# General edge path selected for every input, and zeroing of the layer-1 accumulation tables moved to a stage of its own

A Trainium2 kernel in raw Bass, reviewed for correctness before it was run.

## The reference

~~~python
import numpy as np
import jax
import jax.numpy as jnp
def _softmax(x, axis=-1):
    return jax.nn.softmax(x, axis=axis)
def _gelu(x):
    return jax.nn.gelu(x, approximate=True)
def _silu(x):
    return jax.nn.silu(x)
def _sigmoid(x):
    return jax.nn.sigmoid(x)
def _layernorm(x, axis=-1, eps=1e-05):
    m = jnp.mean(x, axis=axis, keepdims=True)
    v = jnp.var(x, axis=axis, keepdims=True)
    return (x - m) / jnp.sqrt(v + eps)
def _scatter_add(tgt, idx, src, axis=0):
    return tgt.at[idx].add(src)
def _segment_sum(src, seg, n):
    return jax.ops.segment_sum(src, seg, n)
kernel_name = 'mk_gnn_resnorm_d2_gnn_r8_2c115c'
def setup_inputs(seed: int=0):
    np.random.seed(seed)
    _w = jnp.asarray
    def _rec_inputs():
        import jax
        import jax.numpy as jnp
        _gk = jax.random.key(seed)
        x = -0.0007083 + 1.001 * jax.random.normal(jax.random.fold_in(_gk, 1), (12500, 48), jnp.float32)
        _s = jax.random.randint(jax.random.fold_in(_gk, 2), (200000,), 0, 12500, jnp.int32)
        _d = jax.random.randint(jax.random.fold_in(_gk, 3), (200000,), 0, 12500, jnp.int32)
        _loop = jnp.arange(12500, dtype=jnp.int32)
        src = jnp.concatenate([_s, _d, _loop])
        dst = jnp.concatenate([_d, _s, _loop])
        _o = jnp.argsort(dst, stable=True)
        src = src[_o]
        dst = dst[_o]
        edge_attr_40 = jax.random.uniform(jax.random.fold_in(_gk, 13), (412500, 40), jnp.float32, 0.0, 1)
        edge_type_8 = jax.random.randint(jax.random.fold_in(_gk, 15), (412500,), 0, 8, jnp.int32)
        edge_weight = jax.random.uniform(jax.random.fold_in(_gk, 16), (412500,), jnp.float32, 0.0, 6.99999)
        edge_weight1 = jax.random.uniform(jax.random.fold_in(_gk, 17), (412500, 1), jnp.float32, 0.0, 1)
        node_type_119 = jax.random.randint(jax.random.fold_in(_gk, 18), (12500,), 0, 119, jnp.int32)
        node_vec = jax.random.uniform(jax.random.fold_in(_gk, 19), (12500,), jnp.float32, 0.0, 1.49999)
        return (x, src, dst, edge_attr_40, edge_type_8, edge_weight, edge_weight1, node_type_119, node_vec)
    x, src, dst, edge_attr_40, edge_type_8, edge_weight, edge_weight1, node_type_119, node_vec = _rec_inputs()
    def _L0_gnn_setup():
        import jax, jax.numpy as jnp
        import numpy as np
        CUTOFF = 6.0
        LN_EPS = 1e-05
        key = jax.random.key(seed)
        ks = jax.random.split(key, 16)
        N, E, H, R, NEL, G = (6250, 100000, 48, 40, 119, 32)
        inp = {'h': jax.random.normal(ks[0], (N, H), jnp.float32), 'edge_index': jax.random.randint(ks[1], (2, E), 0, N, jnp.int64), 'edge_attr': jax.random.uniform(ks[2], (E, R), jnp.float32), 'distances': jax.random.uniform(ks[3], (E,), jnp.float32) * 7.0, 'atom_z': jax.random.randint(ks[4], (N,), 0, NEL, jnp.int64), 'node_mult': jax.random.uniform(ks[5], (N,), jnp.float32) + 0.5, 'batch': jnp.zeros((N,), jnp.int64), 'W1': jax.random.normal(ks[6], (H, R), jnp.float32) / np.sqrt(R), 'b1': jax.random.normal(ks[7], (H,), jnp.float32) * 0.01, 'W2': jax.random.normal(ks[8], (H, H), jnp.float32) / np.sqrt(H), 'b2': jax.random.normal(ks[9], (H,), jnp.float32) * 0.01, 'emb': jax.random.normal(ks[10], (NEL, G), jnp.float32) * 0.01, 'adaptW': jax.random.normal(ks[11], (G, G), jnp.float32) * 0.01, 'gamma': jnp.ones((H,), jnp.float32), 'beta': jnp.zeros((H,), jnp.float32)}
        return inp
    _L0_gnn_all = _L0_gnn_setup()
    _L0_gnn_in = {k: v for k, v in _L0_gnn_all.items() if k in ('W1', 'b1', 'W2', 'b2', 'emb', 'adaptW', 'gamma', 'beta')}
    del _L0_gnn_all
    def _L1_gnn_setup():
        import jax, jax.numpy as jnp
        import numpy as np
        N_NODES = 6250
        N_EDGES = 200000
        IN_FEAT = 48
        OUT_FEAT = 48
        NUM_RELS = 8
        key = jax.random.key(seed)
        ks = jax.random.split(key, 9)
        s1 = float(np.sqrt(2.0) * np.sqrt(6.0 / (IN_FEAT + IN_FEAT)))
        s2 = float(np.sqrt(2.0) * np.sqrt(6.0 / (IN_FEAT + OUT_FEAT)))
        return {'inputs': jax.random.normal(ks[0], (N_NODES, IN_FEAT), dtype=jnp.float32), 'norm': jax.random.uniform(ks[1], (N_EDGES, 1), dtype=jnp.float32), 'weight1': jax.random.uniform(ks[2], (NUM_RELS, IN_FEAT, IN_FEAT), jnp.float32, -s1, s1), 'weight2': jax.random.uniform(ks[3], (NUM_RELS, IN_FEAT, OUT_FEAT), jnp.float32, -s2, s2), 'bias1': jax.random.normal(ks[4], (IN_FEAT,), dtype=jnp.float32) * 0.1, 'bias2': jax.random.normal(ks[5], (OUT_FEAT,), dtype=jnp.float32) * 0.1, 'src': jax.random.randint(ks[6], (N_EDGES,), 0, N_NODES, dtype=jnp.int64) if jax.config.jax_enable_x64 else jax.random.randint(ks[6], (N_EDGES,), 0, N_NODES).astype(jnp.int32), 'dst': jax.random.randint(ks[7], (N_EDGES,), 0, N_NODES).astype(jnp.int32), 'rel_type': jax.random.randint(ks[8], (N_EDGES,), 0, NUM_RELS).astype(jnp.int32)}
    _L1_gnn_all = _L1_gnn_setup()
    _L1_gnn_in = {k: v for k, v in _L1_gnn_all.items() if k in ('weight1', 'weight2', 'bias1', 'bias2')}
    del _L1_gnn_all
    return {'x': x, 'src': src, 'dst': dst, 'edge_attr_40': edge_attr_40, 'edge_type_8': edge_type_8, 'edge_weight': edge_weight, 'edge_weight1': edge_weight1, 'node_type_119': node_type_119, 'node_vec': node_vec, 'L0_gnn_W1': _L0_gnn_in['W1'], 'L0_gnn_b1': _L0_gnn_in['b1'], 'L0_gnn_W2': _L0_gnn_in['W2'], 'L0_gnn_b2': _L0_gnn_in['b2'], 'L0_gnn_emb': _L0_gnn_in['emb'], 'L0_gnn_adaptW': _L0_gnn_in['adaptW'], 'L0_gnn_gamma': _L0_gnn_in['gamma'], 'L0_gnn_beta': _L0_gnn_in['beta'], 'L1_gnn_weight1': _L1_gnn_in['weight1'], 'L1_gnn_weight2': _L1_gnn_in['weight2'], 'L1_gnn_bias1': _L1_gnn_in['bias1'], 'L1_gnn_bias2': _L1_gnn_in['bias2']}
def reference(x, src, dst, edge_attr_40, edge_type_8, edge_weight, edge_weight1, node_type_119, node_vec, L0_gnn_W1, L0_gnn_b1, L0_gnn_W2, L0_gnn_b2, L0_gnn_emb, L0_gnn_adaptW, L0_gnn_gamma, L0_gnn_beta, L1_gnn_weight1, L1_gnn_weight2, L1_gnn_bias1, L1_gnn_bias2):
    import jax
    import jax.numpy as jnp
    def _L0_gnn_ref(h, edge_index, edge_attr, distances, atom_z, node_mult, batch, W1, b1, W2, b2, emb, adaptW, gamma, beta):
        import jax, jax.numpy as jnp
        import numpy as np
        CUTOFF = 6.0
        LN_EPS = 1e-05
        src, dst = (edge_index[0], edge_index[1])
        N = h.shape[0]
        gate = jax.nn.silu(edge_attr @ W1.T + b1) @ W2.T + b2
        ei = emb[atom_z[src]]
        ej = emb[atom_z[dst]]
        adapt_logit = jnp.sum(ei * (ej @ adaptW.T), axis=-1, keepdims=True)
        gate = gate + adapt_logit
        cw = jnp.where(distances < CUTOFF, 0.5 * (jnp.cos(jnp.pi * distances / CUTOFF) + 1.0), 0.0)
        mj = node_mult[dst]
        msg = gate * h[dst] * (cw * mj)[:, None]
        agg = jax.ops.segment_sum(msg, src, num_segments=N)
        tot = jax.ops.segment_sum(mj, src, num_segments=N)
        agg = agg / jnp.clip(tot, 1e-08, None)[:, None]
        x = h + agg
        mu = jnp.mean(x, axis=-1, keepdims=True)
        var = jnp.mean(jnp.square(x - mu), axis=-1, keepdims=True)
        return (x - mu) / jnp.sqrt(var + LN_EPS) * gamma + beta
    def _L1_gnn_ref(inputs, norm, weight1, weight2, bias1, bias2, src, dst, rel_type):
        import jax, jax.numpy as jnp
        import numpy as np
        N_NODES = 6250
        N_EDGES = 200000
        IN_FEAT = 48
        OUT_FEAT = 48
        NUM_RELS = 8
        h1 = jax.nn.relu(jnp.einsum('ni,rij->nrj', inputs, weight1) + bias1)
        h2 = jnp.einsum('nrj,rjo->nro', h1, weight2)
        msg = h2[src, rel_type] * norm
        agg = jax.ops.segment_sum(msg, dst, num_segments=inputs.shape[0])
        return jax.nn.relu(agg + bias2)
    edge_index = jnp.stack([src, dst])
    batch0 = jnp.zeros((12500,), jnp.int32)
    x = _layernorm(x + _L0_gnn_ref(x, edge_index, edge_attr_40, edge_weight, node_type_119, node_vec, batch0, L0_gnn_W1, L0_gnn_b1, L0_gnn_W2, L0_gnn_b2, L0_gnn_emb, L0_gnn_adaptW, L0_gnn_gamma, L0_gnn_beta), axis=-1)
    x = _layernorm(x + _L1_gnn_ref(x, edge_weight1, L1_gnn_weight1, L1_gnn_weight2, L1_gnn_bias1, L1_gnn_bias2, src, dst, edge_type_8), axis=-1)
    return x
_drawn_inputs = setup_inputs
def setup_inputs(seed=0):
    import zlib
    import numpy as np
    out = dict(_drawn_inputs(seed))
    spreads = {'L0_gnn_gamma': (1.0, 0.2), 'L0_gnn_beta': (0.0, 0.1)}
    factors = {'edge_attr_40': 6.344,
     'edge_weight': 5.199,
     'node_vec': 6.772,
     'L0_gnn_W1': 3.705,
     'L0_gnn_b1': 64.0,
     'L0_gnn_W2': 3.538,
     'L0_gnn_b2': 200.0,
     'L0_gnn_emb': 64.0,
     'L0_gnn_adaptW': 64.0,
     'L1_gnn_bias2': 3.002}
    for name, (base, spread) in spreads.items():
        noise = np.random.default_rng([zlib.crc32(name.encode()), seed]).standard_normal(out[name].shape)
        drawn = base * np.exp(spread * noise) if base else spread * noise
        out[name] = jnp.asarray(drawn.astype(out[name].dtype))
    for name, factor in factors.items():
        out[name] = (out[name] * factor).astype(out[name].dtype)
    return out
~~~

## The kernel before

This version passed the check below.

Parts that the change does not touch are left out, as marked.

~~~python
from contextlib import ExitStack
import concourse.bass as bass
from concourse import mybir
F32 = mybir.dt.float32
I32 = mybir.dt.int32
I16 = mybir.dt.int16
U8 = mybir.dt.uint8
BF16 = mybir.dt.bfloat16
ALU = mybir.AluOpType
ACT = mybir.ActivationFunctionType
AX = mybir.AxisListType
P = 128
N, H, E, R, Z, G, RELS = 12500, 48, 412500, 40, 119, 32, 8
TILES = 8
GE = TILES * P
NG = 4 * -(-E // (4 * GE))
NODE_TILES = 4
NS = NODE_TILES * P
STEPS = 2 * -(-(N + P) // (2 * NS))
NP = STEPS * NS
PAD_NODE = N
DUMP = NP - P
DW = H + 1 + G
PARTS = 3
WW = PARTS * DW
FG = 4
FP = NG // FG
LOW = 128
HIGH = NP // LOW
BLOCKS = NP // P
MW = H + 1
PI = 3.141592653589793
CUTOFF = 6.0
EPS = 1e-5
def wait_in_loop(eng, c, sem, value):
    eng.wait_ge(sem, value)
    eng.sem_inc(c["waits_passed"], 1)
def ways(eng, c, body):
    windowed = eng.value_load(c["sorted"][0:1, 0:1], min_val=0, max_val=1)
    with eng.If(windowed == 1):
        body(True)
# ... lines 42 to 53 left out
def prepare_edges(nc, t, c):
    with ExitStack() as ctx:
        def sb(name, shape, dt=F32):
            return ctx.enter_context(nc.sbuf_tensor("pe_" + name, shape, dt))
        def sem(name):
            return ctx.enter_context(nc.semaphore("pe_" + name))
        COLS = [P, NG, TILES]
        ROWS = [FP, FG, GE]
        zeros = sb("zeros", [P, NP // (2 * P) * MW])
        dist = sb("dist", COLS)
        inside = sb("inside", COLS)
# ... lines 65 to 77 left out
        ps_base = ctx.enter_context(nc.psum_tensor("pe_ps_base", [P, 512], F32))
        ps_bad = ctx.enter_context(nc.psum_tensor("pe_ps_bad", [1, 512], F32))
# ... lines 80 to 86 left out
        iotas = sem("iotas")
        zeroed = sem("zeroed")
        dve = sem("dve")
        dist_clamped = sem("dist_clamped")
# ... lines 91 to 99 left out
        base_all = sem("base_all")
        block = ctx.enter_context(nc.Block())
        def rows(flat):
            return flat.rearrange("(q a e) -> q a e", q=FP, a=FG)
        @block.sync
        def _(sp):
# ... lines 106 to 129 left out
            sp.wait_ge(consts_in, 16 * 9)
        @block.gpsimd
        def _(pool):
            nc.gpsimd.iota(c["iota_p"][:], pattern=[[0, 1]], base=0, channel_multiplier=1).then_inc(iotas, 1)
            nc.gpsimd.iota(c["iota_row"][:], pattern=[[1, P]], base=0, channel_multiplier=0).then_inc(iotas, 1)
            nc.gpsimd.iota(c["dump"][:], pattern=[[0, 1]], base=DUMP, channel_multiplier=1).then_inc(iotas, 1)
            pool.wait_ge(zeroed, 1)
            for k in range(TILES):
                for half in range(2):
                    pool.dma_start(t["acc0"][k].rearrange("(b p a) f -> b p (a f)", b=2, p=P)[half],
                                   zeros[:]).then_inc(c["acc0_done"][k], 16)
            for k in range(TILES):
                pool.wait_ge(c["acc0_done"][k], 32)
        @block.vector
        def _(v):
            v.memset(zeros[:], 0.0).then_inc(zeroed, 1)
            v.memset(half_pi[:], PI / 2).then_inc(dve, 1)
            v.memset(c["ones"][:], 1.0).then_inc(dve, 1)
# ... lines 148 to 156 left out
            v.tensor_scalar(c["earlier_mask"][:], c["iota_rowf"][:], c["iota_pf"][:], None, ALU.is_lt)
            v.tensor_scalar(c["ident"][:], c["iota_rowf"][:], c["iota_pf"][:], None, ALU.is_equal).then_inc(dve, 1)
            v.wait_ge(dist_in, 16)
            v.tensor_scalar(inside[:], dist[:], CUTOFF, None, ALU.is_lt).then_inc(dve, 1)
# ... lines 161 to 176 left out
            v.wait_ge(dve, 20)
            v.tensor_scalar(worst[:], worst[:], 0.0, None, ALU.is_gt).then_inc(worst_ready, 1)
            v.wait_ge(src_in, 16)
            v.tensor_copy(ids16[:, :, 0, :], row_i[1][:]).then_inc(dve, 1)
            v.tensor_scalar(row_i[0][:], row_i[1][:], 7, None, ALU.arith_shift_right).then_inc(dve, 1)
            v.wait_ge(dve, 22)
            v.tensor_copy(ids8[:, :, 0, :], row_i[0][:]).then_inc(dve, 1)
            v.wait_ge(dve, 23)
            v.tensor_scalar(row_i[0][:], row_i[1][:], LOW - 1, None, ALU.bitwise_and).then_inc(dve, 1)
            v.wait_ge(dve, 24)
            v.tensor_copy(ids8[:, :, 1, :], row_i[0][:]).then_inc(ids_ready, 1)
            v.wait_ge(cols_in, 32)
            v.tensor_copy(pack0[:, :, 0, :], col_i[0][:]).then_inc(dve, 1)
            v.scalar_tensor_tensor(col_i[1][:].rearrange("p g k -> p (g k)"), col_i[0][:].rearrange("p g k -> p (g k)"),
                                   float(RELS), col_i[1][:].rearrange("p g k -> p (g k)"), ALU.mult, ALU.add)\
             .then_inc(row_ready, 1)
            v.wait_ge(cosine, 1)
            v.tensor_scalar(dist[:], dist[:], 1.0, 0.5, ALU.add, ALU.mult).then_inc(dve, 1)
            v.wait_ge(dve, 26)
            v.tensor_tensor(pack0[:, :, 1, :], dist[:], inside[:], ALU.mult).then_inc(pack0_ready, 1)
            v.wait_ge(bad_ready, 1)
            v.tensor_scalar(c["sorted"][:], ps_bad[0:1, 0:1], 0.0, None, ALU.is_equal).then_inc(dve, 1)
            v.wait_ge(norm_in, 32)
            v.tensor_copy(base_f[:], col_i[0][0:1, :, 0]).then_inc(base_ready, 1)
            v.wait_ge(base_ready, 1)
            v.tensor_scalar(col_i[0][:], col_i[0][:], P - 1, None, ALU.bitwise_and).then_inc(dve, 1)
            v.wait_ge(dve, 28)
            v.tensor_copy(pack0[:, :, 0, :], col_i[0][:]).then_inc(pack1_ready, 1)
            v.wait_ge(base_all, 1)
            v.tensor_copy(base_i[:], ps_base[:, 0:NG]).then_inc(dve, 1)
            v.wait_ge(dve, 29)
            v.tensor_scalar(c["block"][:], base_i[0:1, :], 7, None, ALU.arith_shift_right).then_inc(dve, 1)
            v.tensor_scalar(offset_i[:], base_i[:], P - 1, None, ALU.bitwise_and).then_inc(dve, 1)
            v.wait_ge(dve, 31)
            v.tensor_scalar(c["in_first"][:], offset_i[:], c["iota_pf"][:], None, ALU.is_le).then_inc(dve, 1)
            v.tensor_scalar(c["in_next"][:], offset_i[:], c["iota_pf"][:], None, ALU.is_gt).then_inc(dve, 1)
            v.wait_ge(dve, 33)
        @block.scalar
        def _(act):
            act.wait_ge(dve, 1)
            act.wait_ge(dist_clamped, 1)
            act.activation(dist[:], dist[:], ACT.Sin, bias=half_pi[:], scale=-PI / CUTOFF).then_inc(cosine, 1)
        @block.tensor
        def _(pe):
            pe.wait_ge(worst_ready, 1)
            pe.matmul(ps_bad[0:1, 0:1], worst[:], c["ones"][0:FP, 0:1], start=True, stop=True).then_inc(bad_ready, 1)
            pe.wait_ge(base_ready, 1)
            pe.matmul(ps_base[:, 0:NG], c["ones"][0:1, :], base_f[:], start=True, stop=True).then_inc(base_all, 1)
def prepare_nodes(nc, t, c):
    with ExitStack() as ctx:
        def sb(name, shape, dt=F32):
            return ctx.enter_context(nc.sbuf_tensor("pn_" + name, shape, dt))
        def sem(name):
            return ctx.enter_context(nc.semaphore("pn_" + name))
# ... lines 231 to 241 left out
        ps_emb = ctx.enter_context(nc.psum_tensor("pn_ps_emb", [P, 512], F32))
        ps_ej = ctx.enter_context(nc.psum_tensor("pn_ps_ej", [P, 2, NODE_TILES, 512 // NODE_TILES], F32))
# ... lines 244 to 251 left out
        parts_out = [sem(f"parts_out{s}") for s in range(2)]
        block = ctx.enter_context(nc.Block())
        def load(sp, n, s):
            sp.dma_start(zrow[:, s, :], t["z"][bass.DynSlice(n * NS, NS)].partition_broadcast(P)).then_inc(nodes_in[s], 16)
# ... lines 256 to 261 left out
        def _(sp):
# ... lines 263 to 274 left out
            for s in range(2):
                sp.wait_ge(parts_out[s], STEPS // 2 * 16)
        @block.vector
        def _(v):
            v.wait_ge(emb_in, 64)
# ... lines 280 to 283 left out
            with v.Fori(0, STEPS // 2) as i:
                for s in range(2):
                    n = i * 2 + s
                    v.wait_ge(nodes_in[s], i * 32 + 32)
                    v.wait_ge(step, n * 6 + 5)
                    v.tensor_scalar(onehot[:, s, :], zrow[:, s, :], c["iota_pf"][:], None, ALU.is_equal).then_inc(onehot_ready, 1)
                    v.wait_ge(looked_up, n + 1)
                    v.tensor_copy(row[:, s, :, MW:DW], ps_ej[:, s, :, 0:G]).then_inc(step, 1)
# ... lines 292 to 307 left out
def one_of_equals(v, c, step, base, key_col, key_row, same, earlier, count, dump_off, index):
    v.tensor_tensor(same, key_row.rearrange("p (t j) -> p t j", t=TILES),
                    key_col.unsqueeze(2).broadcast_to([P, TILES, P]), ALU.is_equal).then_inc(step, 1)
    v.tensor_tensor(dump_off, c["dumpf"][:].broadcast_to([P, TILES]), key_col, ALU.subtract).then_inc(step, 1)
    v.wait_ge(step, base + 1)
# ... lines 313 to 319 left out
def layer0_edges(nc, t, c):
    with ExitStack() as ctx:
        def sb(name, shape, dt=F32):
            return ctx.enter_context(nc.sbuf_tensor("e0_" + name, shape, dt))
        def sem(name):
            return ctx.enter_context(nc.semaphore("e0_" + name))
        def ps(name, shape):
            return ctx.enter_context(nc.psum_tensor("e0_" + name, shape, F32))
        HALF = TILES // 2
# ... lines 329 to 388 left out
        step = sem("step")
        block = ctx.enter_context(nc.Block())
        acc_done = c["acc0_done"]
        def wide(x, n):
            return x.unsqueeze(2).broadcast_to([P, TILES, n])
# ... lines 394 to 410 left out
        def loads(sp, windowed):
            with sp.Fori(0, NG // 2) as i:
                for s in range(2):
                    load(sp, i, s, windowed)
        def scatters_of_all(pool, windowed):
            def gathers(i, s):
                wait_in_loop(pool, c, pack_in[s], i * 32 + 32)
                for k in range(TILES):
                    nc.gpsimd.indirect_dma_start(raw[:, s, k, :], None, t["window_rows"],
                                                 bass.IndirectOffsetOnAxis(ap=dst_col[s][:, k:k + 1], axis=0)).then_inc(gathered[s], 16)
            def scatters(i, s):
                wait_in_loop(pool, c, summed_ready, i * 2 + s + 1)
                for k in range(TILES):
                    wait_in_loop(pool, c, acc_done[k], (i * 2 + s) * 16 + 32)
                    nc.gpsimd.indirect_dma_start(t["acc0"][k], bass.IndirectOffsetOnAxis(ap=index[s][:, k:k + 1], axis=0),
                                                 summed[:, s, k, :], None, compute_op=ALU.add).then_inc(acc_done[k], 16)
            if windowed:
                with pool.Fori(0, NG // 2) as i:
# ... lines 429 to 440 left out
            for k in range(TILES):
                pool.wait_ge(acc_done[k], NG * 16 + 32)
        def turns(eng, turn):
            turn(0, 0, 0, True)
# ... lines 445 to 448 left out
        def act_all(act, windowed):
            def silu(g, s, half):
                act.wait_ge(pre_ready, g * 2 + half + 1)
                act.activation(c["silu"][0:H, s, half * 512:(half + 1) * 512], ps_pre[:], ACT.Silu,
                               bias=c["b1"][:]).then_inc(silu_ready, 1)
            def take_sum(g, s):
                act.wait_ge(sum_ready, g + 1)
                for k in range(TILES):
                    act.wait_ge(acc_done[k], g * 16 + 16)
                act.activation(index[s][:], index_f[:, s, :], ACT.Copy)
                act.activation(summed[:, s, :, :], ps_sum[:, 0:TILES * MW].rearrange("p (t f) -> p t f", t=TILES),
# ... lines 460 to 474 left out
        def pe_all(pe, windowed):
            def pre(g, s, half, first):
                if not (first and half == 0):
                    wait_in_loop(pe, c, silu_ready, g * 2 + half)
                pe.matmul(ps_pre[:], c["w1t"][:], attr[:, s, half * 512:(half + 1) * 512], start=True, stop=True)\
                  .then_inc(pre_ready, 1)
# ... lines 481 to 497 left out
            def turn(g, s, i, first):
# ... lines 499 to 505 left out
                if not first:
                    emb_of_src(g - 1, 1 - s, isinstance(g, int) and g == 1)
                wait_in_loop(pe, c, attr_in[s], i * (32 if windowed else 16) + (32 if windowed else 16))
                pre(g, s, 0, first)
                wait_in_loop(pe, c, z_masked_ready, g + 1)
# ... lines 511 to 543 left out
        def vector_all(v, windowed):
            def embeddings(g, s):
                if windowed:
                    v.wait_ge(of_dst_ready, g + 1)
                else:
                    v.tensor_tensor(of_dst[:, s, :, :], raw[:, s, :, 0:DW], raw[:, s, :, DW:2 * DW], ALU.add).then_inc(c["gather_sums"], 1)
                    v.wait_ge(c["gather_sums"], g * 2 + 1)
# ... lines 551 to 573 left out
            def turn(g, s, i, first):
                v.wait_ge(ids_in[s], i * 48 + 48)
                v.tensor_scalar(is_high[0:HIGH, :], ids8[0:HIGH, s, 0, :], c["iota_pf"][0:HIGH, :], None, ALU.is_equal).then_inc(high_ready, 1)
                v.tensor_tensor(same[:, s, :, :], ids16[:, s, 0, :].rearrange("p (t j) -> p t j", t=TILES), wide(src_early[:, s, :], P),
                                ALU.is_equal).then_inc(same_ready, 1)
                v.wait_ge(z_rows, g + 1)
                v.scalar_tensor_tensor(z_masked[:], ids8[:, s, 1, :], c["iota_pf"][:], ps_z[:], ALU.is_equal, ALU.mult)\
                 .then_inc(z_masked_ready, 1)
                v.wait_ge(same_ready, g + 1)
                v.tensor_tensor(before[:, s, :, :], same[:, s, :, :], c["after"][:].unsqueeze(1).broadcast_to([P, TILES, P]), ALU.mult)\
                 .then_inc(before_ready, 1)
                if windowed:
                    v.tensor_tensor(node_of[:], c["iota_pf"][:], ids16[:, s, 1, 0:1], ALU.add).then_inc(c["node_of_ready"], 1)
                    v.wait_ge(c["node_of_ready"], g + 1)
                    v.tensor_scalar(in_window[:, s, :], ids16[:, s, 1, :], node_of[:], None, ALU.is_equal).then_inc(window_ready, 1)
                    v.wait_ge(window_ready, g + 1)
                v.wait_ge(before_ready, g + 1)
                v.wait_ge(z_masked_ready, g + 1)
                v.sem_inc(ids_free, 1)
                if not first:
                    if isinstance(g, int):
                        j = (g - 1) // 2
                    else:
                        j = i - 1 if s == 0 else i
                    v.wait_ge(pack_in[1 - s], j * (16 if windowed else 32) + (16 if windowed else 32))
                    if not windowed:
                        v.wait_ge(gathered[1 - s], j * 128 + 128)
                    embeddings(g - 1, 1 - s)
                v.wait_ge(z_spread, g + 1)
                v.tensor_scalar(is_type[:], ps_z[0:Z, :], c["iota_pf"][0:Z, :], None, ALU.is_equal).then_inc(type_ready, 1)
                if not first:
                    message(g - 1, 1 - s, (g - 1) * 8)
            v.sem_inc(ids_free, 2)
            v.sem_inc(pack_free, 2)
            turns(v, turn)
            last_in = NG // 2 * (16 if windowed else 32)
            v.wait_ge(pack_in[1], last_in)
            if not windowed:
# ... lines 612 to 615 left out
        def _(sp):
            ways(sp, c, lambda windowed: loads(sp, windowed))
        @block.gpsimd
        def _(pool):
            ways(pool, c, lambda windowed: scatters_of_all(pool, windowed))
        @block.scalar
        def _(act):
            ways(act, c, lambda windowed: act_all(act, windowed))
        @block.tensor
        def _(pe):
            ways(pe, c, lambda windowed: pe_all(pe, windowed))
        @block.vector
        def _(v):
            ways(v, c, lambda windowed: vector_all(v, windowed))
class Steps:
    def __init__(self, sem, each):
# ... lines 632 to 637 left out
LN_STEPS = 6
# ... lines 639 to 657 left out
def layer0_nodes(nc, t, c):
    with ExitStack() as ctx:
        def sb(name, shape, dt=F32):
            return ctx.enter_context(nc.sbuf_tensor("n0_" + name, shape, dt))
        def sem(name):
            return ctx.enter_context(nc.semaphore("n0_" + name))
# ... lines 664 to 674 left out
        ps_t = ctx.enter_context(nc.psum_tensor("n0_ps_t", [H, 512], F32))
        ps_h1 = ctx.enter_context(nc.psum_tensor("n0_ps_h1", [2 * H, 2, 512], F32))
        ps_h2 = ctx.enter_context(nc.psum_tensor("n0_ps_h2", [P, NODE_TILES, 512], F32))
# ... lines 678 to 689 left out
        wb_in = sem("wb_in")
        block = ctx.enter_context(nc.Block())
        @block.sync
        def _(sp):
            with sp.Fori(0, STEPS) as i:
# ... lines 695 to 701 left out
                wait_in_loop(sp, c, nodes_out, i * 32 + 32)
        @block.vector
        def _(v):
            st = Steps(step, TILES - 1 + 4 + 2 * LN_STEPS + 3)
# ... lines 706 to 738 left out
        def _(act):
            act.wait_ge(wb_in, 1)
            for half in range(2):
                act.dma_start(c["wb"][half * H:(half + 1) * H, :, half * H:(half + 1) * H],
                              t["wb"].rearrange("(q b) i o -> b i q o", b=2)[half]).then_inc(c["wb_done"], 16)
            act.wait_ge(c["wb_done"], 32)
            with act.Fori(0, STEPS) as i:
# ... lines 746 to 750 left out
                    act.activation(h1T[:, q, :], ps_h1[:, q % 2, :], ACT.Relu, bias=c["ba"][:]).then_inc(h1_ready, 1)
        @block.tensor
        def _(pe):
            pe.wait_ge(c["wb_done"], 32)
            with pe.Fori(0, STEPS) as i:
                wait_in_loop(pe, c, x1_ready, i + 1)
                for a in range(NODE_TILES):
                    last = pe.transpose(ps_t[:, a * P:(a + 1) * P], x1[:, a, :], c["ident"][:])
                last.then_inc(x1T_in_psum, 1)
                wait_in_loop(pe, c, x1T_ready, i + 1)
                for q in range(RELS // 2):
                    if q >= 2:
                        wait_in_loop(pe, c, h1_ready, i * (RELS // 2) + q - 1)
                    pe.matmul(ps_h1[:, q % 2, :], c["wa"][:, q * 2 * H:(q + 1) * 2 * H], x1T[:], start=True, stop=True)\
                      .then_inc(h1_in_psum, 1)
                wait_in_loop(pe, c, h1_ready, i * (RELS // 2) + RELS // 2)
                for a in range(NODE_TILES):
                    for q in range(RELS // 2):
                        last = pe.matmul(ps_h2[:, a, q * 2 * H:(q + 1) * 2 * H], h1T[:, q, a * P:(a + 1) * P], c["wb"][:, q, :],
                                         start=True, stop=True)
                last.then_inc(h2_in_psum, 1)
def layer1_edges(nc, t, c):
    with ExitStack() as ctx:
        def sb(name, shape, dt=F32):
            return ctx.enter_context(nc.sbuf_tensor("e1_" + name, shape, dt))
        def sem(name):
            return ctx.enter_context(nc.semaphore("e1_" + name))
        row_col = [sb(f"row_col{s}", [P, TILES], I32) for s in range(2)]
        pack = sb("pack", [P, 2, 2, TILES])
        dst_row = sb("dst_row", [P, 2, GE], I32)
        dst_col = sb("dst_col", [P, 2, TILES], I32)
        of_src = sb("of_src", [P, 2, TILES, H])
        same = sb("same", [P, 2, TILES, P])
        earlier = sb("earlier", [P, TILES, P])
        count = sb("count", [P, TILES])
        dump_off = sb("dump_off", [P, TILES])
        index = [sb(f"index{s}", [P, TILES], I32) for s in range(2)]
        msg = sb("msg", [P, 2, TILES, H])
        summed = sb("summed", [P, 2, TILES, H])
        zeros = sb("zeros", [P, NP // (2 * P) * H])
        ps_sum = [ctx.enter_context(nc.psum_tensor(f"e1_ps_sum{s}", [P, 512], F32)) for s in range(2)]
        edges_in = [sem(f"edges_in{s}") for s in range(2)]
        slot_free = sem("slot_free")
        gathered = [sem(f"gathered{s}") for s in range(2)]
        zeroed = sem("zeroed")
        step = sem("step")
        index_ready = sem("index_ready")
        onehot_ready = sem("onehot_ready")
        msg_ready = sem("msg_ready")
        sum_ready = sem("sum_ready")
        summed_ready = sem("summed_ready")
        first_added = sem("first_added")
        next_added = sem("next_added")
        block = ctx.enter_context(nc.Block())
        acc_done = c["acc1_done"]
        def cols(name, g):
            return t[name][:, bass.DynSlice(g, 1), :].rearrange("p g k -> p (g k)")
        def loads(sp, windowed):
            with sp.Fori(0, NG // 2) as i:
                for s in range(2):
                    g = i * 2 + s
# ... lines 812 to 816 left out
                        sp.dma_start(dst_row[:, s, :],
                                     t["dst_flat"][bass.DynSlice(g * GE, GE)].partition_broadcast(P)).then_inc(edges_in[s], 16)
        def pool_all(pool, windowed):
            each = 32 if windowed else 64
            def gathers(i, s):
                wait_in_loop(pool, c, edges_in[s], i * each + each)
                for k in range(TILES):
                    nc.gpsimd.indirect_dma_start(of_src[:, s, k, :], None, t["h2"],
                                                 bass.IndirectOffsetOnAxis(ap=row_col[s][:, k:k + 1], axis=0)).then_inc(gathered[s], 16)
            def scatters(i, s):
                wait_in_loop(pool, c, index_ready, i * 2 + s + 1)
                wait_in_loop(pool, c, summed_ready, i * 2 + s + 1)
                for k in range(TILES):
                    wait_in_loop(pool, c, acc_done[k], (i * 2 + s) * 16 + 32)
                    nc.gpsimd.indirect_dma_start(t["acc1"][k], bass.IndirectOffsetOnAxis(ap=index[s][:, k:k + 1], axis=0),
                                                 summed[:, s, k, :], None, compute_op=ALU.add).then_inc(acc_done[k], 16)
            if windowed:
                with pool.Fori(0, NG // 2) as i:
                    gathers(i, 0)
                    gathers(i, 1)
                return
            pool.wait_ge(zeroed, 1)
            for k in range(TILES):
                for half in range(2):
                    pool.dma_start(t["acc1"][k].rearrange("(b p a) f -> b p (a f)", b=2, p=P)[half],
                                   zeros[:]).then_inc(acc_done[k], 16)
            gathers(0, 0)
            with pool.Fori(0, NG // 2 - 1) as i:
                gathers(i, 1)
                scatters(i, 0)
                gathers(i + 1, 0)
                scatters(i, 1)
            gathers(NG // 2 - 1, 1)
            scatters(NG // 2 - 1, 0)
            scatters(NG // 2 - 1, 1)
            for k in range(TILES):
                pool.wait_ge(acc_done[k], NG * 16 + 32)
        def act_all(act):
            with act.Fori(0, NG // 2) as i:
                for s in range(2):
                    g = i * 2 + s
                    act.wait_ge(sum_ready, g + 1)
                    for k in range(TILES):
                        act.wait_ge(acc_done[k], g * 16 + 16)
                    act.activation(summed[:, s, :, :], ps_sum[s][:, 0:TILES * H].rearrange("p (t f) -> p t f", t=TILES),
                                   ACT.Copy).then_inc(summed_ready, 1)
        def pe_all(pe, windowed):
            with pe.Fori(0, NG // 2) as i:
                for s in range(2):
                    g = i * 2 + s
                    wait_in_loop(pe, c, msg_ready, g + 1)
                    for k in range(TILES):
                        at = 0 if windowed else k * H
                        last = pe.matmul(ps_sum[s][:, at:at + H], same[:, s, k, :], msg[:, s, k, :],
                                         start=(k == 0 or not windowed), stop=(k == TILES - 1 or not windowed))
# ... lines 872 to 883 left out
        def windowed_sums(v):
            def messages(g, s, i):
                v.wait_ge(edges_in[s], i * 32 + 32)
                v.tensor_tensor(same[:, s, :, :], c["iota_rowf"][:].unsqueeze(1).broadcast_to([P, TILES, P]),
                                pack[:, s, 0, :].unsqueeze(2).broadcast_to([P, TILES, P]), ALU.is_equal).then_inc(onehot_ready, 1)
                v.wait_ge(gathered[s], i * 128 + 128)
                v.tensor_tensor(msg[:, s, :, :], of_src[:, s, :, :], pack[:, s, 1, :].unsqueeze(2).broadcast_to([P, TILES, H]),
                                ALU.mult).then_inc(onehot_ready, 1)
                v.wait_ge(onehot_ready, g * 2 + 2)
                v.sem_inc(msg_ready, 1)
                v.sem_inc(slot_free, 1)
            v.memset(c["agg"][:], 0.0).then_inc(zeroed, 1)
            v.wait_ge(zeroed, 1)
            v.sem_inc(slot_free, 2)
            messages(0, 0, 0)
            messages(1, 1, 0)
            with v.Fori(1, NG // 2) as i:
                for s in range(2):
                    add_to_blocks(v, i * 2 + (s - 2), s, block_of(v, i * 2 + (s - 2)))
                    messages(i * 2 + s, s, i)
            for s in range(2):
                add_to_blocks(v, NG - 2 + s, s, block_of(v, NG - 2 + s))
        def table_sums(v):
            v.memset(zeros[:], 0.0).then_inc(zeroed, 1)
            v.sem_inc(slot_free, 2)
            with v.Fori(0, NG // 2) as i:
                for s in range(2):
                    g = i * 2 + s
                    base = g * 5
                    v.wait_ge(edges_in[s], i * 64 + 64)
                    for k in range(TILES):
                        v.wait_ge(acc_done[k], g * 16 + 16)
                    one_of_equals(v, c, step, base, dst_col[:, s, :], dst_row[:, s, :], same[:, s, :, :], earlier[:], count[:],
                                  dump_off[:], index[s][:]).then_inc(index_ready, 1)
                    v.wait_ge(gathered[s], i * 128 + 128)
                    v.tensor_tensor(msg[:, s, :, :], of_src[:, s, :, :], pack[:, s, 1, :].unsqueeze(2).broadcast_to([P, TILES, H]),
                                    ALU.mult).then_inc(msg_ready, 1)
                    v.wait_ge(index_ready, g + 1)
                    v.wait_ge(msg_ready, g + 1)
                    v.sem_inc(slot_free, 1)
        @block.sync
        def _(sp):
            ways(sp, c, lambda windowed: loads(sp, windowed))
        @block.gpsimd
        def _(pool):
            ways(pool, c, lambda windowed: pool_all(pool, windowed))
        @block.scalar
        def _(act):
            ways(act, c, lambda windowed: None if windowed else act_all(act))
        @block.tensor
        def _(pe):
            ways(pe, c, lambda windowed: pe_all(pe, windowed))
        @block.vector
        def _(v):
            ways(v, c, lambda windowed: windowed_sums(v) if windowed else table_sums(v))
def collect_tables(nc, t, c):
    with ExitStack() as ctx:
        acc = ctx.enter_context(nc.sbuf_tensor("ct_acc", [P, TILES, NODE_TILES, H], F32))
        acc_in = ctx.enter_context(nc.semaphore("ct_acc_in"))
        step = ctx.enter_context(nc.semaphore("ct_step"))
        summed = ctx.enter_context(nc.semaphore("ct_summed"))
        block = ctx.enter_context(nc.Block())
        def loads(sp):
            sp.sem_inc(summed, 1)
            with sp.Fori(0, STEPS) as i:
                wait_in_loop(sp, c, summed, i + 1)
                for k in range(TILES):
                    sp.dma_start(acc[:, k, :, :], node_rows(t["acc1"][k], i)).then_inc(acc_in, 16)
        def sums(v):
            with v.Fori(0, STEPS) as i:
# ... lines 954 to 962 left out
        def _(sp):
            ways(sp, c, lambda windowed: None if windowed else loads(sp))
        @block.vector
        def _(v):
            ways(v, c, lambda windowed: None if windowed else sums(v))
def layer1_nodes(nc, t, c):
    with ExitStack() as ctx:
        def sb(name, shape, dt=F32):
            return ctx.enter_context(nc.sbuf_tensor("n1_" + name, shape, dt))
        def sem(name):
            return ctx.enter_context(nc.semaphore("n1_" + name))
# ... lines 974 to 984 left out
        nodes_out = sem("nodes_out")
        block = ctx.enter_context(nc.Block())
        @block.sync
        def _(sp):
            with sp.Fori(0, STEPS) as i:
# ... lines 990 to 992 left out
                wait_in_loop(sp, c, nodes_out, i * 16 + 16)
        @block.vector
        def _(v):
            st = Steps(step, 3 + LN_STEPS)
# ... lines 997 to 1014 left out
def program(nc, t):
    with ExitStack() as ctx:
        def sb(name, shape, dt=F32):
            return ctx.enter_context(nc.sbuf_tensor(name, shape, dt))
        def dram(name, shape, dt=F32):
            return nc.dram_tensor(name, shape, dt).ap()
        t["window_rows"] = dram("window_rows", [NP, WW], BF16)
        t["ids16"] = dram("ids16", [NG, 2, GE], I16)
        t["ids8"] = dram("ids8", [NG, 2, GE], U8)
        t["pack0"] = dram("pack0", [P, NG, 2, TILES])
        t["pack1"] = dram("pack1", [P, NG, 2, TILES])
        t["row"] = dram("row_of_edge", [P, NG, TILES], I32)
        t["acc0"] = [dram(f"acc0_{k}", [NP, MW]) for k in range(TILES)]
        t["acc1"] = [dram(f"acc1_{k}", [NP, H]) for k in range(TILES)]
        t["x1"] = dram("x1_rows", [NP, H])
        t["h2_wide"] = dram("h2_rows", [NP, RELS * H])
        t["h2"] = t["h2_wide"].rearrange("n (r f) -> (n r) f", r=RELS)
        c = {
            "iota_p": sb("iota_p", [P, 1], I32), "iota_row": sb("iota_row", [P, P], I32), "dump": sb("dump", [P, 1], I32),
            "iota_pf": sb("iota_pf", [P, 1]), "iota_rowf": sb("iota_rowf", [P, P]), "dumpf": sb("dumpf", [P, 1]),
            "ones": sb("ones", [P, P]), "ones_bf": sb("ones_bf", [P, P], BF16), "eps": sb("eps", [P, 1]), "after": sb("after", [P, P], BF16),
            "earlier_mask": sb("earlier_mask", [P, P]), "ident": sb("ident", [P, P]),
            "sorted": sb("sorted", [1, 1], I32), "z_table": sb("z_table", [HIGH, LOW], BF16),
            "emb_parts": sb("emb_parts", [Z, PARTS, G], BF16), "block": sb("block", [1, NG], I32),
            "in_first": sb("in_first", [P, NG]), "in_next": sb("in_next", [P, NG]), "agg": sb("agg", [P, BLOCKS, H]),
            "gather_sums": ctx.enter_context(nc.semaphore("gather_sums")),
            "node_of_ready": ctx.enter_context(nc.semaphore("node_of_ready")),
            "silu": sb("silu", [64, 2, GE]),
            "w1t": sb("w1t", [R, H]), "b1": sb("b1", [H, 1]), "w2b": sb("w2b", [H + 1, H]),
            "gamma": sb("gamma", [P, H]), "beta": sb("beta", [P, H]), "bias2": sb("bias2", [P, H]),
            "wa": sb("wa", [H, RELS * H]), "ba": sb("ba", [2 * H, 1]), "wb": sb("wb", [2 * H, RELS // 2, 2 * H]),
            "acc0_done": [ctx.enter_context(nc.semaphore(f"acc0_done{k}")) for k in range(TILES)],
            "acc1_done": [ctx.enter_context(nc.semaphore(f"acc1_done{k}")) for k in range(TILES)],
            "waits_passed": ctx.enter_context(nc.semaphore("waits_passed")),
            "wb_done": ctx.enter_context(nc.semaphore("wb_done")),
        }
        prepare_edges(nc, t, c)
        prepare_nodes(nc, t, c)
        layer0_edges(nc, t, c)
        layer0_nodes(nc, t, c)
        layer1_edges(nc, t, c)
        collect_tables(nc, t, c)
        layer1_nodes(nc, t, c)
def kernel(x, src, dst, edge_attr_40, edge_type_8, edge_weight, edge_weight1, node_type_119, node_vec,
           L0_gnn_W1, L0_gnn_b1, L0_gnn_W2, L0_gnn_b2, L0_gnn_emb, L0_gnn_adaptW, L0_gnn_gamma, L0_gnn_beta,
           L1_gnn_weight1, L1_gnn_weight2, L1_gnn_bias1, L1_gnn_bias2):
    import numpy as np
    import concourse.bacc as bacc
    from concourse.bass_utils import run_bass_kernel_spmd as run
    def edges(a, fill):
        flat = np.full(NG * GE, fill, a.dtype)
        flat[:E] = a.reshape(E)
        return np.ascontiguousarray(flat.reshape(NG, TILES, P).transpose(2, 0, 1)), flat
    def nodes(a):
        rows = np.zeros((NP, *a.shape[1:]), a.dtype)
        rows[:N] = a
        return rows
    src_cols, src_flat = edges(np.asarray(src), PAD_NODE)
    dst_cols, dst_flat = edges(np.asarray(dst), PAD_NODE)
    attr = np.zeros((R, NG * GE), np.float32)
    attr[:, :E] = np.asarray(edge_attr_40).T
    wa = np.asarray(L1_gnn_weight1)
    arrays = {
# ... lines 1078 to 1085 left out
        "bias2": np.asarray(L1_gnn_bias2), "ba": np.tile(np.asarray(L1_gnn_bias1), 2)[:, None],
# ... lines 1087 to 1090 left out
    t = {name: nc.dram_tensor(f"in_{name}", a.shape, mybir.dt.from_np(a.dtype), kind="ExternalInput").ap()
         for name, a in arrays.items()}
    t["out"] = nc.dram_tensor("result", (NP, H), F32, kind="ExternalOutput").ap()
# ... lines 1094 to 1097 left out
~~~

## The change

The kernel has two ways of walking the edges: a windowed way for edges sorted by destination, and a table way that gathers and scatter-adds through DRAM for any order. This version sets the `sorted` flag so that every run takes the table way, which puts that way under the same check. The eight `acc1` tables are now cleared in a new stage, `zero_tables`, which finishes before `layer1_edges` begins. The edge loops of layer 1 then start with `acc1_done[k]` at a settled 32, as layer 0 already does with `acc0_done`.

~~~diff
--- before.py
+++ after.py
@@ -194,9 +194,9 @@
             v.tensor_scalar(dist[:], dist[:], 1.0, 0.5, ALU.add, ALU.mult).then_inc(dve, 1)
             v.wait_ge(dve, 26)
             v.tensor_tensor(pack0[:, :, 1, :], dist[:], inside[:], ALU.mult).then_inc(pack0_ready, 1)
             v.wait_ge(bad_ready, 1)
-            v.tensor_scalar(c["sorted"][:], ps_bad[0:1, 0:1], 0.0, None, ALU.is_equal).then_inc(dve, 1)
+            v.tensor_scalar(c["sorted"][:], ps_bad[0:1, 0:1], -1.0, None, ALU.is_equal).then_inc(dve, 1)
             v.wait_ge(norm_in, 32)
             v.tensor_copy(base_f[:], col_i[0][0:1, :, 0]).then_inc(base_ready, 1)
             v.wait_ge(base_ready, 1)
             v.tensor_scalar(col_i[0][:], col_i[0][:], P - 1, None, ALU.bitwise_and).then_inc(dve, 1)
@@ -768,8 +768,27 @@
                     for q in range(RELS // 2):
                         last = pe.matmul(ps_h2[:, a, q * 2 * H:(q + 1) * 2 * H], h1T[:, q, a * P:(a + 1) * P], c["wb"][:, q, :],
                                          start=True, stop=True)
                 last.then_inc(h2_in_psum, 1)
+def zero_tables(nc, t, c):
+    with ExitStack() as ctx:
+        zeros = ctx.enter_context(nc.sbuf_tensor("zt_zeros", [P, NP // (2 * P) * H], F32))
+        zeroed = ctx.enter_context(nc.semaphore("zt_zeroed"))
+        block = ctx.enter_context(nc.Block())
+        def fills(pool):
+            pool.wait_ge(zeroed, 1)
+            for k in range(TILES):
+                for half in range(2):
+                    pool.dma_start(t["acc1"][k].rearrange("(b p a) f -> b p (a f)", b=2, p=P)[half],
+                                   zeros[:]).then_inc(c["acc1_done"][k], 16)
+            for k in range(TILES):
+                pool.wait_ge(c["acc1_done"][k], 32)
+        @block.gpsimd
+        def _(pool):
+            ways(pool, c, lambda windowed: None if windowed else fills(pool))
+        @block.vector
+        def _(v):
+            ways(v, c, lambda windowed: None if windowed else v.memset(zeros[:], 0.0).then_inc(zeroed, 1))
 def layer1_edges(nc, t, c):
     with ExitStack() as ctx:
         def sb(name, shape, dt=F32):
             return ctx.enter_context(nc.sbuf_tensor("e1_" + name, shape, dt))
@@ -786,9 +805,8 @@
         dump_off = sb("dump_off", [P, TILES])
         index = [sb(f"index{s}", [P, TILES], I32) for s in range(2)]
         msg = sb("msg", [P, 2, TILES, H])
         summed = sb("summed", [P, 2, TILES, H])
-        zeros = sb("zeros", [P, NP // (2 * P) * H])
         ps_sum = [ctx.enter_context(nc.psum_tensor(f"e1_ps_sum{s}", [P, 512], F32)) for s in range(2)]
         edges_in = [sem(f"edges_in{s}") for s in range(2)]
         slot_free = sem("slot_free")
         gathered = [sem(f"gathered{s}") for s in range(2)]
@@ -834,13 +852,8 @@
                 with pool.Fori(0, NG // 2) as i:
                     gathers(i, 0)
                     gathers(i, 1)
                 return
-            pool.wait_ge(zeroed, 1)
-            for k in range(TILES):
-                for half in range(2):
-                    pool.dma_start(t["acc1"][k].rearrange("(b p a) f -> b p (a f)", b=2, p=P)[half],
-                                   zeros[:]).then_inc(acc_done[k], 16)
             gathers(0, 0)
             with pool.Fori(0, NG // 2 - 1) as i:
                 gathers(i, 1)
                 scatters(i, 0)
@@ -903,9 +916,8 @@
                     messages(i * 2 + s, s, i)
             for s in range(2):
                 add_to_blocks(v, NG - 2 + s, s, block_of(v, NG - 2 + s))
         def table_sums(v):
-            v.memset(zeros[:], 0.0).then_inc(zeroed, 1)
             v.sem_inc(slot_free, 2)
             with v.Fori(0, NG // 2) as i:
                 for s in range(2):
                     g = i * 2 + s
@@ -1051,8 +1063,9 @@
         prepare_edges(nc, t, c)
         prepare_nodes(nc, t, c)
         layer0_edges(nc, t, c)
         layer0_nodes(nc, t, c)
+        zero_tables(nc, t, c)
         layer1_edges(nc, t, c)
         collect_tables(nc, t, c)
         layer1_nodes(nc, t, c)
 def kernel(x, src, dst, edge_attr_40, edge_type_8, edge_weight, edge_weight1, node_type_119, node_vec,
~~~

## The check

The check is the build for the chip, then a run in the instruction-level simulator with its race detector on. The run must end, and the outputs must be finite and agree with the reference within bounds. The ways it can end:

A. it passes
B. a data race: two accesses to the same memory (SBUF, PSUM or DRAM) that nothing orders, a PSUM bank conflict among them
C. a semaphore race: a wait that different increments can meet, or an increment or clear that is not ordered with a wait and can change what the wait sees
D. deadlock or hang: instructions wait on each other for ever, whether the build finds the cycle, the simulator stops, or the run times out
E. NaN or inf turns up in an output or on the way
F. wrong values: finite, but they differ from the reference by more than the check allows
G. a read of memory that was never written or still holds another tile's data, or an access out of bounds
H. the build refuses the kernel: no space, an operand or instruction that the hardware rules do not allow, or a check of the builder such as low-precision accumulation
I. the chip stops the program with an error

## The review, before the run

**Flag.** `ps_bad` is a matmul of 0/1 flags against ones, so it is never negative. `is_equal` with -1.0 therefore always gives 0, inside `min_val=0, max_val=1`. The `dve` count is unchanged. Every `ways` call now runs `body(False)`. That code was built before but did not run on these sorted edges, so it is the real subject.

**`zero_tables`.** NP = 26·512 = 13312, so each fill is [128, 52·48 = 2496], which matches `zt_zeros`. The tile takes 9984 bytes per partition, and layer 1 gives the same amount back. The memset raises `zeroed`, and pool waits for it before the DMAs. Each `acc1_done[k]` gets 2·16 = 32, and pool waits for 32 on all eight before the block ends. Reuse of the tile's bytes and the first scatter therefore both come after the fills. An empty windowed body already occurs for the scalar engine in layer 1. No use of the removed `zeros` remains; `zeroed` in layer 1 serves only `windowed_sums`.

**`acc1_done` in layer 1.** Vector and scalar wait for `g * 16 + 16`.
- At g=0 that is 16. Previously it could be met by part of two concurrent fills; now the value is already 32.
- At g=1 it is 32, also already there.
- At g=2 it is 48, which is scatter 0 finished.

Pool waits for `g*16+32` before each scatter, so table k has one scatter in flight. The final value, 404·16+32 = 6496, matches the closing wait.

**Slot reuse in layer 1.** Completion of scatter g-2 implies the scalar copy of g-2, which implies the matmuls of g-2. Vector waits for it before writing `same`, `index` or `msg`, and scalar before writing `summed`. PE rewrites `ps_sum[s]` only after `msg_ready` g+1, which lies behind the same wait. The two slots use different PSUM banks. Eight outputs of 48 columns are 384 of 512, each a closed group.

**Loads and gathers.** `edges_in` takes four DMAs, 64 per trip, and both readers wait for `i*64+64`. `gathered` takes 8·16 = 128 per trip. `slot_free` starts at 2 and rises once vector has waited for `gathered`, `index_ready` and `msg_ready`. Reloading `row_col`, `dst_col`, `dst_row` and `pack`, and regathering `of_src`, is therefore ordered.

**Deadlock.** Pool runs gather 0, gather 1, scatter 0, gather 2, scatter 1. Gather 2 needs vector to have finished group 0. Vector's group 2 needs scatter 0, which pool has issued by then. No cycle.

**Layer 0, table way.** `pack_in` is 32 and `attr_in` 16 per trip in the visible waits. The slot index `j` is right for both parities. `gather_sums` is waited for at `g*2+1` before the next sum. Message and scatter code is shared with the tested way, and `acc0_done` also begins at 32.

**Values.** In layer 1, per tile, `same` sums equal destinations. One edge keeps the node's row, and the others go to `DUMP + p`, distinct per partition and above 12500. Three bf16 parts summed into fp32 should keep the precision. `collect_tables` covers 26·4 = 104 blocks, all of `agg`. Its `summed` semaphore is raised by sync once and then by vector in a chain, so it is ordered.

**Least trust.** The unshown parts of the table way: the end of `one_of_equals` (five `step` increments against `base = g * 5`), the layer-0 load and free waits without the window matmuls, and the sums in `collect_tables`. A missing order there would never have shown on sorted edges. The added gathers and scatters also lengthen the simulation.

Chances: A 0.74, B 0.06, C 0.07, D 0.04, E 0.01, F 0.04, G 0.02, H 0.01, I 0.01.

Forecast: A.

## The result

The version passed the check.

## An earlier try

An earlier version of this change failed with a semaphore race:

~~~text
SemaphoreRace: DVE (I-3747) waits for semaphore $110 acc1_done0 >= 16, which can be met by Pool (I-3052) (incremented it to 16) and also by Pool (I-3053) (incremented it to 32): on hardware the wait may pass after either.
~~~

From that version to this one:

~~~diff
--- before.py
+++ after.py
@@ -763,37 +763,55 @@
                         wait_in_loop(pe, c, h1_ready, i * (RELS // 2) + q - 1)
                     pe.matmul(ps_h1[:, q % 2, :], c["wa"][:, q * 2 * H:(q + 1) * 2 * H], x1T[:], start=True, stop=True)\
                       .then_inc(h1_in_psum, 1)
                 wait_in_loop(pe, c, h1_ready, i * (RELS // 2) + RELS // 2)
                 for a in range(NODE_TILES):
                     for q in range(RELS // 2):
                         last = pe.matmul(ps_h2[:, a, q * 2 * H:(q + 1) * 2 * H], h1T[:, q, a * P:(a + 1) * P], c["wb"][:, q, :],
                                          start=True, stop=True)
                 last.then_inc(h2_in_psum, 1)
+def zero_tables(nc, t, c):
+    with ExitStack() as ctx:
+        zeros = ctx.enter_context(nc.sbuf_tensor("zt_zeros", [P, NP // (2 * P) * H], F32))
+        zeroed = ctx.enter_context(nc.semaphore("zt_zeroed"))
+        block = ctx.enter_context(nc.Block())
+        def fills(pool):
+            pool.wait_ge(zeroed, 1)
+            for k in range(TILES):
+                for half in range(2):
+                    pool.dma_start(t["acc1"][k].rearrange("(b p a) f -> b p (a f)", b=2, p=P)[half],
+                                   zeros[:]).then_inc(c["acc1_done"][k], 16)
+            for k in range(TILES):
+                pool.wait_ge(c["acc1_done"][k], 32)
+        @block.gpsimd
+        def _(pool):
+            ways(pool, c, lambda windowed: None if windowed else fills(pool))
+        @block.vector
+        def _(v):
+            ways(v, c, lambda windowed: None if windowed else v.memset(zeros[:], 0.0).then_inc(zeroed, 1))
 def layer1_edges(nc, t, c):
     with ExitStack() as ctx:
         def sb(name, shape, dt=F32):
             return ctx.enter_context(nc.sbuf_tensor("e1_" + name, shape, dt))
         def sem(name):
             return ctx.enter_context(nc.semaphore("e1_" + name))
         row_col = [sb(f"row_col{s}", [P, TILES], I32) for s in range(2)]
         pack = sb("pack", [P, 2, 2, TILES])
         dst_row = sb("dst_row", [P, 2, GE], I32)
         dst_col = sb("dst_col", [P, 2, TILES], I32)
         of_src = sb("of_src", [P, 2, TILES, H])
         same = sb("same", [P, 2, TILES, P])
         earlier = sb("earlier", [P, TILES, P])
         count = sb("count", [P, TILES])
         dump_off = sb("dump_off", [P, TILES])
         index = [sb(f"index{s}", [P, TILES], I32) for s in range(2)]
         msg = sb("msg", [P, 2, TILES, H])
         summed = sb("summed", [P, 2, TILES, H])
-        zeros = sb("zeros", [P, NP // (2 * P) * H])
         ps_sum = [ctx.enter_context(nc.psum_tensor(f"e1_ps_sum{s}", [P, 512], F32)) for s in range(2)]
         edges_in = [sem(f"edges_in{s}") for s in range(2)]
         slot_free = sem("slot_free")
         gathered = [sem(f"gathered{s}") for s in range(2)]
         zeroed = sem("zeroed")
         step = sem("step")
         index_ready = sem("index_ready")
         onehot_ready = sem("onehot_ready")
         msg_ready = sem("msg_ready")
@@ -829,23 +847,18 @@
                 for k in range(TILES):
                     wait_in_loop(pool, c, acc_done[k], (i * 2 + s) * 16 + 32)
                     nc.gpsimd.indirect_dma_start(t["acc1"][k], bass.IndirectOffsetOnAxis(ap=index[s][:, k:k + 1], axis=0),
                                                  summed[:, s, k, :], None, compute_op=ALU.add).then_inc(acc_done[k], 16)
             if windowed:
                 with pool.Fori(0, NG // 2) as i:
                     gathers(i, 0)
                     gathers(i, 1)
                 return
-            pool.wait_ge(zeroed, 1)
-            for k in range(TILES):
-                for half in range(2):
-                    pool.dma_start(t["acc1"][k].rearrange("(b p a) f -> b p (a f)", b=2, p=P)[half],
-                                   zeros[:]).then_inc(acc_done[k], 16)
             gathers(0, 0)
             with pool.Fori(0, NG // 2 - 1) as i:
                 gathers(i, 1)
                 scatters(i, 0)
                 gathers(i + 1, 0)
                 scatters(i, 1)
             gathers(NG // 2 - 1, 1)
             scatters(NG // 2 - 1, 0)
             scatters(NG // 2 - 1, 1)
@@ -898,19 +911,18 @@
             messages(0, 0, 0)
             messages(1, 1, 0)
             with v.Fori(1, NG // 2) as i:
                 for s in range(2):
                     add_to_blocks(v, i * 2 + (s - 2), s, block_of(v, i * 2 + (s - 2)))
                     messages(i * 2 + s, s, i)
             for s in range(2):
                 add_to_blocks(v, NG - 2 + s, s, block_of(v, NG - 2 + s))
         def table_sums(v):
-            v.memset(zeros[:], 0.0).then_inc(zeroed, 1)
             v.sem_inc(slot_free, 2)
             with v.Fori(0, NG // 2) as i:
                 for s in range(2):
                     g = i * 2 + s
                     base = g * 5
                     v.wait_ge(edges_in[s], i * 64 + 64)
                     for k in range(TILES):
                         v.wait_ge(acc_done[k], g * 16 + 16)
                     one_of_equals(v, c, step, base, dst_col[:, s, :], dst_row[:, s, :], same[:, s, :, :], earlier[:], count[:],
@@ -1046,18 +1058,19 @@
             "acc0_done": [ctx.enter_context(nc.semaphore(f"acc0_done{k}")) for k in range(TILES)],
             "acc1_done": [ctx.enter_context(nc.semaphore(f"acc1_done{k}")) for k in range(TILES)],
             "waits_passed": ctx.enter_context(nc.semaphore("waits_passed")),
             "wb_done": ctx.enter_context(nc.semaphore("wb_done")),
         }
         prepare_edges(nc, t, c)
         prepare_nodes(nc, t, c)
         layer0_edges(nc, t, c)
         layer0_nodes(nc, t, c)
+        zero_tables(nc, t, c)
         layer1_edges(nc, t, c)
         collect_tables(nc, t, c)
         layer1_nodes(nc, t, c)
 def kernel(x, src, dst, edge_attr_40, edge_type_8, edge_weight, edge_weight1, node_type_119, node_vec,
            L0_gnn_W1, L0_gnn_b1, L0_gnn_W2, L0_gnn_b2, L0_gnn_emb, L0_gnn_adaptW, L0_gnn_gamma, L0_gnn_beta,
            L1_gnn_weight1, L1_gnn_weight2, L1_gnn_bias1, L1_gnn_bias2):
     import numpy as np
     import concourse.bacc as bacc
     from concourse.bass_utils import run_bass_kernel_spmd as run
~~~

## Which parts matter

Each of these was run through the same check:

- the change without its part at lines 198 to 198 (from `v.tensor_scalar(c["sorted"][:], ps_bad[0:1, 0:1], 0.0, None, ALU.is_eq`) of the kernel before: passed the check

## Why

**The evidence.** The earlier try differs from the passing version only in where the `acc1` tables are cleared. Comparing its diff with the change shows it to be the kernel before plus the flag line. It failed, the kernel before passed, and the version with both parts passed. The change without the flag line also passed.

**The flag.** `ps_bad` is taken to be a sum of 0/1 flags, so `is_equal` with -1.0 gives 0 and every `ways` call takes the table way. The runs agree. The kernel before held the same fills and the same waits in `layer1_edges` and passed, and the race appeared once the flag line changed. So the table way of layer 1 had not run before.

**The fills against the first wait.** NG is 4·101 = 404. In the earlier try, pool issued two fills per table, each with `.then_inc(acc_done[k], 16)`, and waited for neither before `gathers(0, 0)`. In the same block vector waited at g = 0 for `g * 16 + 16`, which is 16. Nothing orders the two fills, so either can supply the 16. That is the tool's report: `>= 16`, met by one increment to 16 and another to 32.

The accumulators were not exposed by that wait, because each scatter has its own wait for `(i * 2 + s) * 16 + 32`, which is 32 at g = 0. The fault was the ambiguous wait itself.

Now the fills run in `zero_tables`, which closes with `pool.wait_ge(c["acc1_done"][k], 32)`. That value needs both fills, so it has only one meaning. Layer 1 opens with the count at 32, and the waits for 16 (g = 0) and 32 (g = 1) are already met. Layer 0 uses the same arrangement for `acc0_done`.

**Every later wait.** Scatter g waits for g·16+32 and raises table k to g·16+48. Vector and scalar at group g wait for g·16+16, which is what scatter g-2 leaves. Pool waits for what scatter g-1 leaves, so one scatter per table is in flight and each threshold has one increment that reaches it. The last scatter, g = 403, leaves 6496, and the closing wait asks for 404·16+32 = 6496.

**Slot reuse.** Scatter g-2 follows the scalar copy of g-2, which follows its matmuls. The vector wait at g therefore frees `same`, `index`, `msg` and, through `msg_ready`, `ps_sum[s]`. The scalar engine's own copy of that wait frees `summed`.

**Small slips (not run).** Starting layer 1 at 0 without changing its offsets would leave vector waiting for 16 at g = 0 with nothing to raise the count; pool would then stop at its `index_ready` wait, before it reaches the first scatter's wait for 32.

**Not settled.** The run without the flag line shows that the added stage does no harm when skipped; it does not exercise the fills. The parts of the table way left out of the print, such as the end of `one_of_equals`, are supported by the final pass and not by printed lines. That a block's end holds the next stage back is supported by layer 0's use of it and by the pass, not by a printed line.

## On a chip

The Trainium skill's page on DMA says that a DMA's 16 is counted up by engines that finish independently, so two DMAs in flight on one semaphore can fill a count together. The code now waits for the full 32 before layer 1 and keeps one scatter per table in flight, so that hazard should not return on a chip. No chip run is shown, and the real timing of the added gathers and scatters is left open.

## The review in hindsight

The forecast was right. The deciding step is in the paragraph on `acc1_done`: "At g=0 that is 16. Previously it could be met by part of two concurrent fills; now the value is already 32." That is the race the earlier try reported, found from the increments and the `g * 16 + 16` wait alone. The review then carried the count through g = 2 and to 6496, which closes the later waits too.

It was also right to treat the table way as code not yet exercised. It gave only the sorted edges as its reason; the kernel before passing and the earlier try failing now support it.

One step stayed unproved: it took the end of `zero_tables` to hold back every engine of the next stage. No printed line states this. The `acc0_done` fills in `prepare_edges` rely on the same thing and would have been the argument to give.

## What to carry to other kernels

When a change switches on a branch that earlier checks never entered, treat the whole branch as new: a pass of the old kernel says nothing about its waits. For each semaphore, list every increment that can reach a wait's threshold, the initial fills included; two unordered DMAs of 16 make a wait for 16 ambiguous even when the data behind it is protected by another wait. Waiting for the full sum before any engine enters the loop settles the starting count; then check of each later threshold that only one set of increments can reach it, as one scatter in flight per table ensures here.
